# A change to a kernel

A Trainium2 kernel in Tile for eight cores. Each change is traced through the code before it is run; then its result is given, and at the end why.

## The kernel

This version passes the check below. Lines that stand in the diff are not repeated here, as marked.

~~~python
import contextlib
import numpy as np
import concourse.bass as bass
import concourse.tile as tile
from concourse import mybir
from concourse.libnrt import PhysicalAddress, get_dma_mask_from_physical, logical_to_physical_core_id
F = mybir.dt.float32
B = mybir.dt.bfloat16
U32 = mybir.dt.uint32
A = mybir.AluOpType
AF = mybir.ActivationFunctionType
X = mybir.AxisListType.X
PSUM = bass.MemoryType.PSUM
POOL = mybir.EngineType.Pool
GROUPS = [list(range(8))]
PAD = -(2.0 ** 99)
HIT = -(2.0 ** 100)
def input_shard_spec():
    c8 = ("core_a", "core_b", "hbm")
    return {
        "L0_attn_hidden_states": (("core_a", "core_b"), "hbm", None),
        "L0_attn_Wq": (c8, None),
        "L0_attn_Wo": (None, c8),
        "L0_ffn_up_w": (c8, None, None),
        "L0_ffn_down_w": (c8, None, None),
        "L0_ffn_shared_up_w": (c8, None),
        "L0_ffn_shared_down_w": (None, c8),
    }
def _phys(arm, rank):
    return logical_to_physical_core_id(arm.logical - arm.logical % 8 + rank)
def _mask(arm, src, dst):
    return get_dma_mask_from_physical(_phys(arm, src), _phys(arm, dst))
def _send(cc, arm, dst_rank, out_ap, in_ap, sem):
    pa = PhysicalAddress.from_phys(_phys(arm, dst_rank))
    cc.remote_dma(out_ap, in_ap, remote_sem=sem, pid=pa.pnc, routing_id=pa.rid,
                  dma_engine_mask=_mask(arm, arm.logical % 8, dst_rank))
def _constants():
    p = np.arange(128)
    e, rt = p // 32, p % 32
    c = {}
    c["ident"] = np.eye(128)
    c["tri"] = (p[:, None] <= p[None, :])
    same = e[:, None] == e[None, :]
    c["pre"] = same & (rt[:, None] < rt[None, :])
    c["inc"] = same & (rt[:, None] <= rt[None, :])
    c["iota"] = np.tile(np.arange(256)[None, :], (128, 1))
    c["row"] = np.stack([512 * (rt // 4) + 256 * (rt % 4 // 2), rt % 2], 1)
    cb = np.concatenate([np.asarray(v, np.float32) for v in c.values()], 1)
    cols, off = {}, 0
    for k, v in c.items():
        cols[k] = (off, v.shape[1])
        off += v.shape[1]
    f = {}
    f["slot"] = p[:, None] + 128 * np.arange(2)[None, :]
    f["trash"] = 3840.0 + p[:, None] + 128 * (np.arange(8)[None, :] % 2)
    cf = np.concatenate([np.asarray(v, np.float32) for v in f.values()], 1)
    off = 0
    for k, v in f.items():
        cols[k] = (off, v.shape[1])
        off += v.shape[1]
    return cb, cf, cols
def kernel(tc, ins, outs):
    import ml_dtypes
    nc = tc.nc
    V = nc.vector
    i = {k[3:]: v[tuple(slice(None) for _ in v.shape)] for k, v in ins.items()}
    out = outs[0][:, :, :]
    xin = i["attn_hidden_states"]
    cb_, cf_, ccol = _constants()
    ctb = nc.inline_tensor(cb_.astype(ml_dtypes.bfloat16), name="ctb")
    ctf = nc.inline_tensor(cf_, name="ctf")
    xg = nc.dram_tensor("xg", [4096, 512], B)
    dense = nc.dram_tensor("dense", [4096 + 256, 512], B)
    with contextlib.ExitStack() as st:
        sb = st.enter_context(tc.tile_pool(name="sb", bufs=1))
        wk = st.enter_context(tc.tile_pool(name="wk", bufs=2))
        ps = st.enter_context(tc.tile_pool(name="ps", bufs=1, space=PSUM))
        def trp():
            return ps.tile([128, 8, 128], B, name="tr", tag="mm", bufs=4)
        def mmp(shape):
            return ps.tile(shape, F, name="mm", tag="mm", bufs=4)
        def pair(which):
            return ps.tile([128, 2, 512], F, name="pr" + which, tag="pr" + which)
        def after(dma, ins):
            tc.add_manual_dep(dma.ins, ins.ins.name,
                              mybir.DependencyInfo(mybir.DependencyClass.Sync, mybir.DependencyReason.DATA),
                              reason="the send takes the DMA engines first")
        def transpose8(blocks, dst, eng):
            tp = trp()
            for n, b_ in enumerate(blocks):
                nc.tensor.transpose(tp[:, n, :], b_, ident)
            n = len(blocks)
            if eng == "a":
                nc.scalar.copy(dst, tp[:, 0:n, :])
            else:
                V.tensor_copy(dst, tp[:, 0:n, :])
        nc.scalar.preload_act_table_set("natural_log_exp_and_others")
# ... lines 98 to 108 stand in the diff
        la = nc.scalar.dma_start
# ... lines 110 to 133 stand in the diff
            return (csf if name in ("slot", "trash") else cst)[:, o:o + n]
        ident = C("ident")
        iota = C("iota")
        ones = sb.tile([128, 128], B, name="ones")
        V.memset(ones[:], 1.0)
        def const(v, name):
            t_ = sb.tile([128, 1], F, name=name)
            V.memset(t_[:], v)
            return t_
        eps5, eps6, neg1 = const(1e-5, "eps5"), const(1e-6, "eps6"), const(-1.0, "neg1")
        def ln_stats(src, name):
            s6 = wk.tile([128, 6], F, name=name + "6", tag="s6")
            V.bn_stats(s6[:], src)
            mv = wk.tile([128, 2], F, name=name + "mv", tag="mv")
            V.bn_aggr(mv[:], s6[:])
            rs = wk.tile([128, 1], F, name=name + "rs", tag="rs")
            nc.scalar.activation(rs[:], mv[:, 1:2], AF.Ln, bias=eps5[:])
# ... lines 151 to 157 stand in the diff
            transpose8([xn[:, t, cc * 128:cc * 128 + 128] for cc in range(4)],
                       xnT[:, :, t * 128:t * 128 + 128], "a")
# ... lines 160 to 180 stand in the diff
                transpose8([wkvn[:, n, j, cc * 128:cc * 128 + 128] for cc in (2 * a, 2 * a + 1) for j in range(4)],
                           wT[:, 2 * a:2 * a + 2, :], "av"[a])
        gwp = trp()
        for cc in range(4):
            nc.tensor.transpose(gwp[:, cc, 0:32], gwn[:, cc * 128:cc * 128 + 128], ident[0:32, 0:32])
        gwT = sb.tile([128, 4, 32], B, name="gwT")
        V.tensor_copy(gwT[:], gwp[:, 0:4, 0:32])
        bvp = mmp([128, 512])
        nc.tensor.matmul(bvp[:], lhsT=ones[0:1, :], rhs=brow[0:1, 512:1024], start=True, stop=True)
        bvb = sb.tile([128, 4, 128], F, name="bvb")
        nc.scalar.copy(bvb[:].rearrange("p g e -> p (g e)"), bvp[:])
        sk = sb.tile([128, 4, 512], B, name="sk", tag="S")
        vx = sb.tile([128, 4, 4, 129], B, name="vx", tag="T")
        nc.gpsimd.memset(vx[:, :, :, 128:129], 1.0)
        for t in range(4):
            kp = mmp([128, 512])
            for cc in range(4):
                nc.tensor.matmul(kp[:], lhsT=xnT[:, cc, t * 128:t * 128 + 128], rhs=wkT[:, cc, :], start=cc == 0, stop=False)
            nc.tensor.matmul(kp[:], lhsT=ones[0:2, :], rhs=brow[:, 0:512], start=False, stop=True)
            ek = wk.tile([128, 512], B, name="ek", tag="em")
            nc.scalar.activation(ek[:], kp[:], AF.Exp, bias=neg1[:])
            V.scalar_tensor_tensor(out=sk[:, t, :], in0=ek[:], scalar=1.0, in1=kp[:], op0=A.min, op1=A.max)
            vp = mmp([128, 512])
            for cc in range(4):
                nc.tensor.matmul(vp[:], lhsT=xnT[:, cc, t * 128:t * 128 + 128], rhs=wvT[:, cc, :], start=cc == 0, stop=cc == 3)
            V.tensor_tensor(vx[:, t, :, 0:128], vp[:].rearrange("p (g e) -> p g e", g=4), bvb[:], A.add)
        kvs = sb.tile([128, 516], B, name="kvs")
        for g2 in range(2):
            kvp = mmp([128, 2, 129])
            for gg in range(2):
                g = g2 * 2 + gg
                for t in range(4):
                    nc.tensor.matmul(kvp[:, gg, :], lhsT=sk[:, t, g * 128:g * 128 + 128], rhs=vx[:, t, g, :], start=t == 0, stop=t == 3)
            if g2:
                V.tensor_copy(kvs[:, g2 * 258:g2 * 258 + 258], kvp[:].rearrange("p g e -> p (g e)"))
            else:
                nc.scalar.copy(kvs[:, g2 * 258:g2 * 258 + 258], kvp[:].rearrange("p g e -> p (g e)"))
        kvr = sb.tile([128, 516], B, name="kvr")
        with tc.collective(replica_groups=GROUPS, shared_outs=[kvr[:]], sems=1, stream="kv") as cc_:
            (s0,) = cc_.sems
            for arm in tc.SwitchCoreId([POOL], n=128):
# ... lines 222 to 256 stand in the diff
        bq1 = sb.tile([128, 16], F, name="bq1")
        V.tensor_copy(bq[:], bqp[:, 0, 0:16])
        V.tensor_scalar(bq1[:], bq[:], 1.0, None, A.add)
        kv = sb.tile([128, 4, 129], B, name="kv")
        ksb = sb.tile([128, 4, 128], B, name="ksb")
        def qhead(h):
            qp = mmp([128, 512])
            for cc in range(4):
                nc.tensor.matmul(qp[:], lhsT=wqT[:, h, cc, :], rhs=xnT[:, cc, :], start=cc == 0, stop=cc == 3)
            eq = wk.tile([128, 512], B, name="eq", tag="eq", bufs=3)
            nc.scalar.activation(eq[:], qp[:], AF.Exp, bias=bq[:, h:h + 1])
            em = wk.tile([128, 512], B, name="em", tag="em")
            V.tensor_scalar(em[:], eq[:], 1.0, None, A.min)
            V.scalar_tensor_tensor(out=sqT[:, h, :], in0=qp[:], scalar=bq1[:, h:h + 1], in1=em[:], op0=A.add, op1=A.max)
        rr = {}
        def norm(j):
            np_ = pair("n")
            for a in range(2):
                nc.tensor.matmul(np_[:, a, :], lhsT=ksb[:, j // 2, :], rhs=sqT[:, 2 * j + a, :], start=True, stop=True)
            r = rr[j] = wk.tile([128, 2, 512], F, name="r", tag="r")
            nc.scalar.activation(r[:], np_[:], AF.Ln, bias=eps6[:])
            nc.scalar.activation(r[:], r[:], AF.Exp, scale=-1.0)
        def attend(j):
            ap_ = pair("a")
# ... lines 281 to 287 stand in the diff
                V.tensor_copy(ksb[:], kv[:, :, 128:129].broadcast_to([128, 4, 128]))
            if j < 8:
                qhead(2 * j)
                qhead(2 * j + 1)
            if AHEAD <= j < 8 + AHEAD:
                norm(j - AHEAD)
            if j > AHEAD:
                attend(j - AHEAD - 1)
        gbp = mmp([128, 2, 32])
        nc.tensor.matmul(gbp[:, 0, :], lhsT=ones[0:1, :], rhs=gbr[:], start=True, stop=True)
        for cc in range(4):
            nc.tensor.matmul(gbp[:, 1, :], lhsT=ones[:], rhs=gwT[:, cc, :], start=cc == 0, stop=cc == 3)
        gbg = sb.tile([128, 2, 32], F, name="gbg")
        V.tensor_copy(gbg[:], gbp[:])
        gb, gsum = gbg[:, 0, :], gbg[:, 1, :]
# ... lines 303 to 314 stand in the diff
        wall = sb.tile([128, 32, 4], B, name="wall")
        gsp = sb.tile([128, 4, 12], F, name="gsp")
        mkp = sb.tile([128, 4, 36], F, name="mkp")
        m8 = sb.tile([128, 2, 4, 8], F, name="m8")
        nc.gpsimd.memset(gsp[:], PAD)
        nc.gpsimd.memset(mkp[:], PAD)
        cs = sb.tile([128, 4], F, name="cs")
        xgp = xg[:, :].rearrange("(r h p b) c -> h r p (b c)", r=8, h=2, b=2)
        zps = {}
        def proj(t):
            zps[t] = pair("na"[t % 2])
            for h in range(16):
                at = sqT[:, h, t * 128:t * 128 + 128]
# ... lines 328 to 398 stand in the diff
        cw = sb.tile([128, 2, 128], B, name="cw")
        V.tensor_copy(cw[:], cwp[:])
        win = sb.tile([128, 2, 128], B, name="win")
        with tc.collective(replica_groups=GROUPS, shared_outs=[win[:]], sems=1, stream="wt") as cc_:
            (s0,) = cc_.sems
# ... lines 404 to 409 stand in the diff
        nc.tensor.matmul(cpp[:, 1:2], lhsT=C("inc"), rhs=cin[:, 127:128], start=True, stop=True)
        cpi = sb.tile([128, 2], F, name="cpi")
        V.tensor_copy(cpi[:], cpp[:])
        oa = sb.tile([128, 256], B, name="oa")
        oh = sb.tile([128, 256], B, name="oh")
        cpb = sb.tile([128, 128], B, name="cpb")
        nc.scalar.activation(cpb[:], ones[:], AF.Copy, scale=cpi[:, 0:1])
        V.tensor_scalar(oa[:], iota, cpi[:, 1:2], None, A.is_ge)
        V.scalar_tensor_tensor(out=oh[:], in0=iota, scalar=cpi[:, 0:1], in1=oa[:], op0=A.is_ge, op1=A.subtract)
# ... lines 419 to 425 stand in the diff
        for s in range(8):
            l_, pr = ohs(s)
            gp = mmp([128, 130])
            tp_ = (pr.start, 0)
            nc.tensor.matmul(gp[:, 0:128], lhsT=l_, rhs=cin[pr, :], start=True, stop=False, tile_position=tp_)
            nc.tensor.matmul(gp[:, 0:128], lhsT=l_, rhs=cpb[pr, :], start=False, stop=True, tile_position=tp_)
            nc.tensor.matmul(gp[:, 128:130], lhsT=l_, rhs=C("row")[pr, :], start=True, stop=True, tile_position=tp_)
            j1 = wk.tile([128, 128], B, name="j1", tag="j1")
            V.tensor_scalar(j1[:], gp[:, 0:128], C("slot")[:, s % 2:s % 2 + 1], 0.0, A.is_le, A.add, accum_out=il[:, s:s + 1])
            V.tensor_scalar(rowf[:, s:s + 1], il[:, s:s + 1], 2.0, gp[:, 128:129], A.mult, A.add)
# ... lines 436 to 508 stand in the diff
                    nc.tensor.matmul(sp, lhsT=ident, rhs=part[:, t // 2, r_, (t % 2) * 512:(t % 2) * 512 + 512], start=False, stop=r_ == 7)
# ... lines 510 to 526 stand in the diff
~~~

## The check

Each version is built for the chip and then run in the instruction-level simulator with its race detector on. The run must end, and the outputs must be finite and agree with the reference within bounds. A version can fail by a data race, a semaphore race, a deadlock, NaN or inf, wrong values, a read of memory that it has not written, or a refusal by the build. The simulator fills memory that was never written with NaN and refuses most reads of bytes that still belong to an earlier tile. Tile gives a tile its slot at its first write; tiles of one tag take their slots in the order in which the code first writes them, while other ready work may be reordered; a deadlock over slots is found when the kernel is built.

## Change 1, to the kernel above

~~~diff
--- before.py
+++ after.py
@@ -98,11 +98,19 @@
         x = sb.tile([128, 4, 512], B, name="x")
         cst = sb.tile([128, cb_.shape[1]], B, name="cst")
         csf = sb.tile([128, cf_.shape[1]], F, name="csf")
-        wqn = sb.tile([128, 2, 512], B, name="wqn")
-        wkvn = sb.tile([128, 2, 4, 512], B, name="wkvn", tag="XE")
-        won = sb.tile([128, 4, 256], B, name="won")
-        sun = sb.tile([128, 512], B, name="sun")
-        sdn = sb.tile([128, 4, 128], B, name="sdn")
+        early = sb.tile([128, 16384], B, name="early", tag="FIN")
+        def part_of(o, cnt, pat=None, **kw):
+            ap = early[:, o:o + cnt]
+            return ap.rearrange(pat, **kw) if pat else ap
+        xnT = part_of(0, 2048, "p (a f) -> p a f", a=4)
+        wkvn = part_of(2048, 4096, "p (n a f) -> p n a f", n=2, a=4)
+        wkv = part_of(6144, 4096, "p (n a f) -> p n a f", n=2, a=4)
+        wqs = part_of(10240, 1024)
+        won = part_of(11264, 1024, "p (a f) -> p a f", a=4)
+        sun = part_of(12288, 512)
+        sdn = part_of(12800, 512, "p (a f) -> p a f", a=4)
+        wqn = part_of(13312, 1024, "p (a f) -> p a f", a=2)
+        xT = part_of(14336, 2048, "p (t a f) -> p t a f", t=4, a=4)
         eun = sb.tile([128, 4, 2, 512], B, name="eun", tag="HS")
         edn = sb.tile([128, 4, 4, 256], B, name="edn", tag="YE")
         ld = nc.sync.dma_start
@@ -110,24 +118,24 @@
         for t in range(4):
             ld(out=x[:, t, :], in_=xin[0, t * 128:(t + 1) * 128, :])
         la(out=cst[:], in_=ctb[:])
-        la(out=wqn[:], in_=i["attn_Wq"].rearrange("(h p) c -> p h c", p=128))
+        la(out=wqn, in_=i["attn_Wq"].rearrange("(h p) c -> p h c", p=128))
+        gwn = sb.tile([32, 512], B, name="gwn")
+        la(out=gwn[:], in_=i["ffn_gate_w"])
         ld(out=wkvn[:, 0], in_=i["attn_Wk"].rearrange("(j p) c -> p j c", p=128))
         ld(out=wkvn[:, 1], in_=i["attn_Wv"].rearrange("(j p) c -> p j c", p=128))
         brow = sb.tile([2, 1024], B, name="brow")
         nc.gpsimd.memset(brow[:, 0:512], 1.0)
         bqn = sb.tile([16, 128], B, name="bqn")
         gbr = sb.tile([1, 32], B, name="gbr")
-        gwn = sb.tile([32, 512], B, name="gwn")
         nc.gpsimd.dma_start(out=brow[0:1, 0:512], in_=i["attn_bk"].unsqueeze(0))
         nc.gpsimd.dma_start(out=brow[0:1, 512:1024], in_=i["attn_bv"].unsqueeze(0))
-        nc.gpsimd.dma_start(out=gwn[:], in_=i["ffn_gate_w"])
-        ld(out=won[:], in_=i["attn_Wo"].rearrange("(o p) e -> p o e", p=128))
-        ld(out=sun[:], in_=i["ffn_shared_up_w"])
-        ld(out=sdn[:], in_=i["ffn_shared_down_w"].rearrange("(o p) e -> p o e", p=128))
+        ld(out=won, in_=i["attn_Wo"].rearrange("(o p) e -> p o e", p=128))
+        ld(out=sun, in_=i["ffn_shared_up_w"])
+        ld(out=sdn, in_=i["ffn_shared_down_w"].rearrange("(o p) e -> p o e", p=128))
         nc.gpsimd.dma_start(out=bqn[:], in_=i["attn_bq"].rearrange("(h d) -> h d", d=128))
         nc.gpsimd.dma_start(out=gbr[:], in_=i["ffn_bias_corr"].unsqueeze(0))
         nc.gpsimd.dma_start(out=csf[:], in_=ctf[:])
-        zero = sb.tile([128, 1088], B, name="zero")
+        zero = sb.tile([128, 544], B, name="zero")
         nc.gpsimd.memset(zero[:], 0.0)
         def C(name):
             o, n = ccol[name]
@@ -151,7 +159,6 @@
             nc.scalar.activation(rs[:], rs[:], AF.Exp, scale=-0.5)
             return mv, rs
         xn = sb.tile([128, 4, 512], B, name="xn", tag="N")
-        xnT = sb.tile([128, 4, 512], B, name="xnT")
         def ln1(t):
             mv, rs = ln_stats(x[:, t, :], f"l1{t}")
             V.tensor_scalar(xn[:, t, :], x[:, t, :], mv[:, 0:1], rs[:], A.subtract, A.mult)
@@ -160,21 +167,21 @@
         big = sb.tile([128, 16384], B, name="big", tag="BIG")
         sqT = big[:, 0:8192].rearrange("p (h f) -> p h f", h=16)
         wqT = big[:, 8192:16384].rearrange("p (h c f) -> p h c f", h=16, c=4)
-        wqs = sb.tile([128, 1024], B, name="wqs")
+        for t in range(4):
+            transpose8([x[:, t, cc * 128:cc * 128 + 128] for cc in range(4)], xT[:, t], "a")
         ln1(0)
         transpose8([wqn[:, h, cc * 128:cc * 128 + 128] for h in range(2) for cc in range(4)],
-                   wqs[:].rearrange("p (h f) -> p h f", f=128), "v")
+                   wqs.rearrange("p (h f) -> p h f", f=128), "v")
         wqd = big[:, 8192:16384].rearrange("p (r f) -> p r f", r=8)
         with tc.collective(replica_groups=GROUPS, shared_outs=[wqd], sems=1, stream="wq") as cc_:
             (s0,) = cc_.sems
-            inc = cc_.remote_dma_broadcast_einops(wqd, wqs[:], remote_sem=s0, repeat="R p f -> S p R f")
+            inc = cc_.remote_dma_broadcast_einops(wqd, wqs, remote_sem=s0, repeat="R p f -> S p R f")
             wq_sent = cc_.last_trigger
             cc_.wait_inc(s0, inc, acquire=[wqd])
         after(ld(out=eun[:], in_=i["ffn_up_w"].rearrange("e (h p) d -> p e h d", p=128)), wq_sent)
         after(ld(out=edn[:], in_=i["ffn_down_w"].rearrange("e (o p) h -> p e o h", p=128)), wq_sent)
         for t in range(1, 4):
             ln1(t)
-        wkv = sb.tile([128, 2, 4, 512], B, name="wkv", tag="X1")
         wkT, wvT = wkv[:, 0], wkv[:, 1]
         for n, wT in ((0, wkT), (1, wvT)):
             for a in range(2):
@@ -222,35 +229,41 @@
                 r_ = arm.logical % 8
                 _send(cc_, arm, r_ ^ 1, kvr[:], kvs[:], s0)
                 cc_.wait_inc(s0, _mask(arm, r_ ^ 1, r_).bit_count(), acquire=[kvr[:]])
-        wst = sb.tile([128, 8, 2176], B, name="wst")
-        wos = sb.tile([128, 2176], B, name="wos")
+        wst = sb.tile([128, 8, 1152], B, name="wst", tag="WO")
+        sst = sb.tile([128, 8, 1024], B, name="sst")
+        wos = sb.tile([128, 1152], B, name="wos")
+        sos = sb.tile([128, 1024], B, name="sos")
         transpose8([won[:, ob, h * 128:h * 128 + 128] for h in range(2) for ob in range(4)],
                    wos[:, 0:1024].rearrange("p (h f) -> p h f", f=128), "v")
         transpose8([sun[:, cc * 128:cc * 128 + 128] for cc in range(4)] + [sdn[:, ob, :] for ob in range(4)],
-                   wos[:, 1024:2048].rearrange("p (h f) -> p h f", f=128), "a")
+                   sos[:].rearrange("p (h f) -> p h f", f=128), "a")
         wgp = mmp([128, 2, 32])
         for h in range(2):
             for ob in range(4):
                 nc.tensor.matmul(wgp[:, h, :], lhsT=won[:, ob, h * 128:h * 128 + 128], rhs=gwT[:, ob, :], start=ob == 0, stop=ob == 3)
-        wgo = wos[:, 2048:2176].rearrange("p (h a f) -> p h a f", h=2, a=2)
+        wgo = wos[:, 1024:1152].rearrange("p (h a f) -> p h a f", h=2, a=2)
         V.tensor_copy(wgo[:, :, 0, :], wgp[:])
         V.tensor_tensor(wgo[:, :, 1, :], wgp[:], wgo[:, :, 0, :], A.subtract)
         with tc.collective(replica_groups=GROUPS, shared_outs=[wst[:]], sems=1, stream="wo") as cc_:
             (s0,) = cc_.sems
             inc = cc_.remote_dma_broadcast_einops(wst[:], wos[:], remote_sem=s0, repeat="R p f -> S p R f")
+            cc_.wait_inc(s0, inc, acquire=[wst[:]])
+        with tc.collective(replica_groups=GROUPS, shared_outs=[sst[:]], sems=1, stream="sh") as cc_:
+            (s0,) = cc_.sems
+            inc = cc_.remote_dma_broadcast_einops(sst[:], sos[:], remote_sem=s0, repeat="R p f -> S p R f")
             wo_sent = cc_.last_trigger
-            cc_.wait_inc(s0, inc, acquire=[wst[:]])
-        dflat = dense[:, :].rearrange("(a b) c -> a (b c)", b=34).rearrange("a (n f) -> a n f", n=16)
+            cc_.wait_inc(s0, inc, acquire=[sst[:]])
+        dflat = dense[:, :].rearrange("(a b) c -> a (b c)", b=34).rearrange("a (n f) -> a n f", n=32)
         for n in range(4):
-            after(ld(out=dflat[:, 4 * n:4 * n + 4, :], in_=zero[:].unsqueeze(1).broadcast_to([128, 4, 1088])), wo_sent)
+            after(ld(out=dflat[:, 8 * n:8 * n + 8, :], in_=zero[:].unsqueeze(1).broadcast_to([128, 8, 544])), wo_sent)
         def woT(h):
             return wst[:, h // 2, (h % 2) * 512:(h % 2) * 512 + 512]
         def wg(h):
-            return wst[:, h // 2, 2048 + (h % 2) * 64:2048 + (h % 2) * 64 + 64]
+            return wst[:, h // 2, 1024 + (h % 2) * 64:1024 + (h % 2) * 64 + 64]
         def suT(hb, cc):
-            return wst[:, hb, 1024 + cc * 128:1024 + cc * 128 + 128]
+            return sst[:, hb, cc * 128:cc * 128 + 128]
         def sdT(hb):
-            return wst[:, hb, 1536:2048]
+            return sst[:, hb, 512:1024]
         bqp = trp()
         nc.tensor.transpose(bqp[:, 0, 0:16], bqn[:], ident[0:16, 0:16])
         bq = sb.tile([128, 16], F, name="bq")
@@ -281,7 +294,7 @@
             for a in range(2):
                 nc.tensor.matmul(ap_[:, a, :], lhsT=kv[:, j // 2, 0:128], rhs=sqT[:, 2 * j + a, :], start=True, stop=True)
             V.tensor_tensor(sqT[:, 2 * j:2 * j + 2, :], ap_[:], rr[j][:], A.mult)
-        AHEAD = 2
+        AHEAD = 1
         for j in range(8 + AHEAD + 1):
             if j == AHEAD:
                 V.tensor_tensor(kv[:].rearrange("p g e -> p (g e)"), kvs[:], kvr[:], A.add)
@@ -303,12 +316,10 @@
         lxp = mmp([128, 4, 32])
         lx = sb.tile([128, 4, 32], F, name="lx")
         for t in range(4):
-            xT = wk.tile([128, 4, 128], B, name="xT", tag="xT")
-            transpose8([x[:, t, cc * 128:cc * 128 + 128] for cc in range(4)], xT[:], "a")
             for cc in range(4):
-                nc.tensor.matmul(lxp[:, t, :], lhsT=xT[:, cc, :], rhs=gwT[:, cc, :], start=cc == 0, stop=cc == 3)
+                nc.tensor.matmul(lxp[:, t, :], lhsT=xT[:, t, cc, :], rhs=gwT[:, cc, :], start=cc == 0, stop=cc == 3)
         V.tensor_copy(lx[:], lxp[:])
-        x1 = sb.tile([128, 4, 512], F, name="x1", tag="X1")
+        x1 = sb.tile([128, 4, 512], F, name="x1")
         x1n = sb.tile([128, 4, 512], B, name="x1n", tag="S")
         x1T = sb.tile([128, 4, 512], B, name="x1T", tag="T")
         mall = sb.tile([128, 32, 4], B, name="mall")
@@ -328,71 +339,158 @@
                 nc.tensor.matmul(zps[t][:, 0, :], lhsT=at, rhs=woT(h), start=h == 0, stop=h == 15)
                 last = nc.tensor.matmul(zps[t][:, 1, 0:64], lhsT=at, rhs=wg(h), start=h == 0, stop=h == 15)
             return last
-        def post(t):
+        def norms(t):
             zp, lz = zps[t][:, 0, :], zps[t][:, 1, 0:64]
-            mv, rs = ln_stats(zp, f"l2{t}")
             u = x1[:, t, :]
+            st_ = {}
+            def stats(src, k):
+                s6 = wk.tile([128, 6], F, name=f"s6{k}{t}", tag="s6")
+                V.bn_stats(s6[:], src)
+                yield
+                mv = wk.tile([128, 2], F, name=f"mv{k}{t}", tag="mv" + k)
+                V.bn_aggr(mv[:], s6[:])
+                rs = wk.tile([128, 1], F, name=f"rs{k}{t}", tag="rs" + k)
+                nc.scalar.activation(rs[:], mv[:, 1:2], AF.Ln, bias=eps5[:])
+                nc.scalar.activation(rs[:], rs[:], AF.Exp, scale=-0.5)
+                st_[k] = mv, rs
+                yield
+            yield from stats(zp, "a")
+            mv, rs = st_["a"]
             V.scalar_tensor_tensor(out=u, in0=zp, scalar=rs[:], in1=x[:, t, :], op0=A.mult, op1=A.add)
-            mv2, rs2 = ln_stats(u, f"l3{t}")
+            yield
+            yield from stats(u, "b")
+            mv2, rs2 = st_["b"]
             lg = wk.tile([128, 32], F, name="lg", tag="lg")
             V.scalar_tensor_tensor(out=lg[:], in0=lz[:, 0:32], scalar=rs[:], in1=lx[:, t, :], op0=A.mult, op1=A.add)
+            yield
             V.scalar_tensor_tensor(out=lg[:], in0=lz[:, 32:64], scalar=rs[:], in1=lg[:], op0=A.mult, op1=A.add)
+            yield
             V.scalar_tensor_tensor(out=lg[:], in0=gsum, scalar=mv2[:, 0:1], in1=lg[:], op0=A.mult, op1=A.subtract)
-            ex = wk.tile([128, 32], F, name="ex", tag="ex")
-            nc.scalar.activation(ex[:], lg[:], AF.Exp, scale=rs2[:])
+            nc.scalar.activation(exs[:, t, :], lg[:], AF.Exp, scale=rs2[:])
+            yield
             nr = wk.tile([128, 1], F, name="nr", tag="nr")
             V.scalar_tensor_tensor(out=nr[:], in0=mv2[:, 0:1], scalar=-1.0, in1=rs2[:], op0=A.mult, op1=A.mult)
             nc.scalar.activation(x1n[:, t, :], u, AF.Identity, scale=rs2[:], bias=nr[:])
+            yield
             V.tensor_tensor(cs[:, t:t + 1], mv[:, 0:1], rs[:], A.mult)
+            yield
+        def route(t):
+            ex = exs[:, t, :]
             sc = wk.tile([128, 32], F, name="sc", tag="sc")
-            V.tensor_scalar(ex[:], ex[:], 1.0, None, A.add)
-            V.reciprocal(sc[:], ex[:])
+            V.tensor_scalar(ex, ex, 1.0, None, A.add)
+            yield
+            V.reciprocal(sc[:], ex)
+            yield
             scc = wk.tile([128, 32], F, name="scc", tag="scc")
             V.tensor_tensor(scc[:], sc[:], gb, A.add)
+            yield
             v4 = scc[:].rearrange("p (g k) -> p g k", k=4)
             mx = wk.tile([128, 8, 2], F, name="mx", tag="mx")
             sm = wk.tile([128, 8, 2], F, name="sm", tag="sm")
             V.tensor_tensor(mx[:], v4[:, :, 0:2], v4[:, :, 2:4], A.max)
             V.tensor_tensor(sm[:], v4[:, :, 0:2], v4[:, :, 2:4], A.add)
+            yield
             ga = wk.tile([128, 8], F, name="ga", tag="ga")
             gm = wk.tile([128, 8], F, name="gm", tag="gm")
             V.tensor_tensor(ga[:], mx[:, :, 0], mx[:, :, 1], A.add)
             V.tensor_tensor(gm[:], sm[:, :, 0], sm[:, :, 1], A.max)
+            yield
             V.tensor_tensor(gsp[:, t, 0:8], ga[:], gm[:], A.max)
+            yield
             V.max(m8[:, 0, t, :], gsp[:, t, :])
+            yield
             V.memset(m8[:, 0, t, 4:8], PAD)
+            yield
             gr = wk.tile([128, 12], F, name="gr", tag="gr")
             V.match_replace(gr[:], m8[:, 0, t, :], gsp[:, t, :], HIT)
+            yield
             V.scalar_tensor_tensor(out=mkp[:, t, 0:32].rearrange("p (g k) -> p g k", k=4),
                                    in0=gr[:, 0:8].unsqueeze(2).broadcast_to([128, 8, 4]), scalar=HIT,
                                    in1=v4, op0=A.is_equal, op1=A.mult)
+            yield
             V.max(m8[:, 1, t, :], mkp[:, t, :])
+            yield
             V.memset(m8[:, 1, t, 4:8], PAD)
+            yield
             mr = wk.tile([128, 36], F, name="mr", tag="mr")
             V.match_replace(mr[:], m8[:, 1, t, :], mkp[:, t, :], HIT)
+            yield
             w = wk.tile([128, 32], F, name="w", tag="w")
             ss = wk.tile([128, 2], F, name="ss", tag="ss")
             V.scalar_tensor_tensor(out=w[:], in0=mr[:, 0:32], scalar=HIT, in1=sc[:], op0=A.is_equal, op1=A.mult, accum_out=ss[:, 0:1])
             V.tensor_scalar(mall[:, :, t], mr[:, 0:32], HIT, None, A.is_equal)
+            yield
             V.tensor_scalar(ss[:, 0:1], ss[:, 0:1], 1e-20, None, A.add)
+            yield
             V.reciprocal(ss[:, 1:2], ss[:, 0:1])
-            return V.tensor_scalar(wall[:, :, t], w[:], ss[:, 1:2], 2.5, A.mult, A.mult)
+            yield
+            V.tensor_scalar(wall[:, :, t], w[:], ss[:, 1:2], 2.5, A.mult, A.mult)
+            yield
+        def together(*gens):
+            gens = list(gens)
+            while gens:
+                for g in list(gens):
+                    if next(g, gens) is gens:
+                        gens.remove(g)
         def spread(a):
             with tc.collective(replica_groups=GROUPS, shared_outs=[xg[:, :]], sems=1, stream=f"xg{a}") as cc_:
                 (s0,) = cc_.sems
                 inc = cc_.remote_dma_broadcast_einops(xgp[a], x1n[:, 2 * a:2 * a + 2, :].rearrange("p t c -> p (t c)"), remote_sem=s0,
                                                       repeat="R p f -> S R p f", exact_deps=True)
                 cc_.wait_inc(s0, inc, acquire=[xgp[a]])
+        exs = sb.tile([128, 4, 32], F, name="exs")
+        euT = sb.tile([128, 4, 2, 4, 128], B, name="euT")
+        edT = sb.tile([128, 4, 2, 512], B, name="edT")
+        xx = sb.tile([128, 8192], B, name="xx", tag="WO")
+        xe = xx[:, 0:4096].rearrange("p (s f) -> p s f", s=8)
+        xeT = xx[:, 4096:8192].rearrange("p (e c f) -> p e c f", e=4, c=4)
+        hs = sb.tile([128, 8, 512], B, name="hs", tag="HS")
+        def blocks(n):
+            e = n // 2
+            tp = trp()
+            if n % 2 == 0:
+                src = [eun[:, e, hb, cc * 128:cc * 128 + 128] for hb in range(2) for cc in range(4)]
+                dst = euT[:, e, :, :, :].rearrange("p h c f -> p (h c) f")
+            else:
+                src = [edn[:, e, ob, hb * 128:hb * 128 + 128] for hb in range(2) for ob in range(4)]
+                dst = edT[:, e, :, :].rearrange("p h (o f) -> p (h o) f", f=128)
+            for k, b_ in enumerate(src):
+                nc.tensor.transpose(tp[:, k, :], b_, ident)
+            return lambda: nc.scalar.copy(dst, tp[:])
+        def share_up(hb):
+            up = mmp([128, 512])
+            for cc in range(4):
+                nc.tensor.matmul(up[:], lhsT=suT(hb, cc), rhs=x1T[:, cc, :], start=cc == 0, stop=cc == 3)
+            rl = wk.tile([128, 512], B, name="rl2", tag="em")
+            nc.scalar.activation(rl[:], up[:], AF.Relu)
+            V.scalar_tensor_tensor(out=hs[:, hb, :], in0=up[:], scalar=0.0, in1=rl[:], op0=A.max, op1=A.mult)
+        st.enter_context(tc.manual_schedule(engines={mybir.EngineType.PE, mybir.EngineType.Activation, mybir.EngineType.DVE}))
         proj(0)
         proj(1)
-        post(0)
+        together(norms(0))
         proj(2)
-        post(1)
+        together(norms(1), route(0))
         spread(0)
-        last_proj = proj(3)
-        post(2)
-        last_route = post(3)
+        proj(3)
+        together(norms(2), route(1))
+        cp_ = [blocks(n) for n in range(4)]
+        n3, r2 = norms(3), route(2)
+        for _ in range(3):
+            next(n3)
+            next(r2)
+        cp_[0]()
+        together(n3, r2)
         spread(1)
+        cp_[1]()
+        cp_.append(blocks(4))
+        cp_[2]()
+        cp_.append(blocks(5))
+        cp_[3]()
+        cp_.append(blocks(6))
+        cp_[4]()
+        cp_.append(blocks(7))
+        cp_[5]()
+        together(route(3))
         cwp = mmp([128, 2, 128])
         nc.tensor.matmul(cwp[:, 0, :], lhsT=mall[:].rearrange("p e t -> p (e t)"), rhs=C("tri"), start=True, stop=True)
         nc.tensor.matmul(cwp[:, 1, :], lhsT=wall[:].rearrange("p e t -> p (e t)"), rhs=ident, start=True, stop=True)
@@ -404,6 +502,10 @@
             inc = cc_.remote_dma_broadcast_einops(win[:].rearrange("p a f -> p (a f)"), cw[:].rearrange("p a f -> p (a f)"), remote_sem=s0,
                                                   rearrange="R (S e t) f -> S (e R t) f", sizes=dict(e=4, t=4))
             cc_.wait_inc(s0, inc, acquire=[win[:]])
+        cp_[6]()
+        cp_[7]()
+        for t in range(4):
+            transpose8([x1n[:, t, cc * 128:cc * 128 + 128] for cc in range(4)], x1T[:, :, t * 128:t * 128 + 128], "a")
         cin, wsl = win[:, 0, :], win[:, 1, :]
         cpp = mmp([128, 2])
         nc.tensor.matmul(cpp[:, 0:1], lhsT=C("pre"), rhs=cin[:, 127:128], start=True, stop=True)
@@ -419,7 +521,6 @@
         il = sb.tile([128, 8], F, name="il")
         rowf = sb.tile([128, 8], F, name="rowf")
         gidx = sb.tile([128, 8], U32, name="gidx")
-        xe = sb.tile([128, 8, 512], B, name="xe", tag="XE")
         def ohs(s):
             e, hf = s // 2, s % 2
             return oh[32 * e:32 * e + 32, hf * 128:hf * 128 + 128], slice(32 * e, 32 * e + 32)
@@ -436,73 +537,83 @@
             V.tensor_tensor(gidx[:, s:s + 1], rowf[:, s:s + 1], gp[:, 129:130], A.add)
             nc.gpsimd.indirect_dma_start(out=xe[:, s, :], out_offset=None, in_=xg[:, :],
                                          in_offset=bass.IndirectOffsetOnAxis(ap=gidx[:, s:s + 1], axis=0))
+        share_up(0)
+        share_up(1)
         ws = sb.tile([128, 8], F, name="ws")
-        for s in range(8):
-            l_, pr = ohs(s)
-            gq = mmp([128, 128])
-            nc.tensor.matmul(gq[:], lhsT=l_, rhs=wsl[pr, :], start=True, stop=True, tile_position=(pr.start, 0))
-            j2 = wk.tile([128, 128], F, name="j2", tag="j2")
-            V.scalar_tensor_tensor(out=j2[:], in0=iota[:, 0:128], scalar=il[:, s:s + 1], in1=gq[:], op0=A.is_equal, op1=A.mult, accum_out=ws[:, s:s + 1])
+        for e in range(4):
+            gq = mmp([128, 2, 128])
+            for hf in range(2):
+                s = 2 * e + hf
+                l_, pr = ohs(s)
+                nc.tensor.matmul(gq[:, hf, :], lhsT=l_, rhs=wsl[pr, :], start=True, stop=True, tile_position=(pr.start, 0))
+                j2 = wk.tile([128, 128], F, name="j2", tag="j2")
+                V.scalar_tensor_tensor(out=j2[:], in0=iota[:, 0:128], scalar=il[:, s:s + 1], in1=gq[:, hf, :], op0=A.is_equal, op1=A.mult, accum_out=ws[:, s:s + 1])
         inv = sb.tile([128, 8], F, name="inv")
         sidx = sb.tile([128, 8], U32, name="sidx")
         V.tensor_scalar(inv[:], il[:], 128.0, None, A.is_ge)
         V.tensor_tensor(inv[:], inv[:], C("trash"), A.mult)
         V.tensor_tensor(sidx[:], inv[:], gidx[:], A.add)
-        euT = sb.tile([128, 4, 2, 4, 128], B, name="euT")
-        edT = sb.tile([128, 4, 2, 512], B, name="edT")
-        with tc.issue_after(last_proj.ins):
-            for e in range(4):
-                transpose8([eun[:, e, hb, cc * 128:cc * 128 + 128] for hb in range(2) for cc in range(4)],
-                           euT[:, e, :, :, :].rearrange("p h c f -> p (h c) f"), "a")
-                transpose8([edn[:, e, ob, hb * 128:hb * 128 + 128] for hb in range(2) for ob in range(4)],
-                           edT[:, e, :, :].rearrange("p h (o f) -> p (h o) f", f=128), "a")
-        xeT = sb.tile([128, 4, 4, 256], B, name="xeT")
-        ht = sb.tile([128, 4, 2, 256], B, name="ht")
+        share_up(2)
+        ht = sb.tile([128, 4, 2, 256], B, name="ht", tag="N")
         ye = sb.tile([128, 8, 512], B, name="ye", tag="YE")
-        for e in range(4):
+        def fetch(e):
             for hf in range(2):
                 transpose8([xe[:, e * 2 + hf, cc * 128:cc * 128 + 128] for cc in range(4)],
                            xeT[:, e, :, hf * 128:hf * 128 + 128], "va"[hf])
+        def up_e(e):
             hp = mmp([128, 2, 256])
             for hb in range(2):
                 for cc in range(4):
                     nc.tensor.matmul(hp[:, hb, :], lhsT=euT[:, e, hb, cc, :], rhs=xeT[:, e, cc, :], start=cc == 0, stop=cc == 3)
-            rl = wk.tile([128, 2, 256], B, name="rl", tag="rl")
+            rl = wk.tile([128, 2, 256], B, name="rl", tag="em")
             nc.scalar.activation(rl[:], hp[:], AF.Relu)
             V.scalar_tensor_tensor(out=ht[:, e, :, :], in0=hp[:], scalar=0.0, in1=rl[:], op0=A.max, op1=A.mult)
+        def down_e(e):
+            yp = pair("na"[e % 2])
+            first = None
             for hf in range(2):
                 s = e * 2 + hf
-                yp = mmp([128, 512])
                 for hb in range(2):
-                    nc.tensor.matmul(yp[:], lhsT=ht[:, e, hb, hf * 128:hf * 128 + 128], rhs=edT[:, e, hb, :], start=hb == 0, stop=hb == 1)
-                nc.scalar.activation(ye[:, s, :], yp[:], AF.Copy, scale=ws[:, s:s + 1])
-                nc.gpsimd.indirect_dma_start(out=dense[:, :], out_offset=bass.IndirectOffsetOnAxis(ap=sidx[:, s:s + 1], axis=0),
-                                             in_=ye[:, s, :], in_offset=None, compute_op=A.add)
+                    nc.tensor.matmul(yp[:, hf, :], lhsT=ht[:, e, hb, hf * 128:hf * 128 + 128], rhs=edT[:, e, hb, :], start=hb == 0, stop=hb == 1)
+                nc.scalar.activation(ye[:, s, :], yp[:, hf, :], AF.Copy, scale=ws[:, s:s + 1])
+                sc_ = nc.gpsimd.indirect_dma_start(out=dense[:, :], out_offset=bass.IndirectOffsetOnAxis(ap=sidx[:, s:s + 1], axis=0),
+                                                   in_=ye[:, s, :], in_offset=None, compute_op=A.add)
+                if hf:
+                    tc.declare_no_dep(sc_.ins, first.ins, reason="the two halves of an expert hold different tokens")
+                first = sc_
+        fetch(0)
+        share_up(3)
+        up_e(0)
+        fetch(1)
+        share_up(4)
+        up_e(1)
+        down_e(0)
+        fetch(2)
+        share_up(5)
+        up_e(2)
+        down_e(1)
+        fetch(3)
+        share_up(6)
+        up_e(3)
+        down_e(2)
+        share_up(7)
+        down_e(3)
+        spp = [pair("n"), pair("a")]
+        sps = []
+        for t in range(4):
+            sp = spp[t // 2][:, t % 2, :]
+            for hb in range(8):
+                nc.tensor.matmul(sp, lhsT=hs[:, hb, t * 128:t * 128 + 128], rhs=sdT(hb), start=hb == 0, stop=False)
+            sps.append(sp)
         part = sb.tile([128, 2, 8, 1024], B, name="part", tag="BIG")
         dv = dense[0:4096, :].rearrange("(s h p b) c -> h s p (b c)", s=8, h=2, b=2)
         with tc.collective(replica_groups=GROUPS, shared_outs=[part[:]], sems=2, stream="rs") as cc_:
             for a in range(2):
                 inc = cc_.remote_dma_broadcast_einops(part[:, a], dv[a], remote_sem=cc_.sems[a], rearrange="R S p f -> S p R f")
                 cc_.wait_inc(cc_.sems[a], inc, acquire=[part[:, a]])
-        for t in range(4):
-            transpose8([x1n[:, t, cc * 128:cc * 128 + 128] for cc in range(4)], x1T[:, :, t * 128:t * 128 + 128], "a")
-        hs = sb.tile([128, 8, 512], B, name="hs", tag="HS")
-        for hb in range(8):
-            up = mmp([128, 512])
-            for cc in range(4):
-                nc.tensor.matmul(up[:], lhsT=suT(hb, cc), rhs=x1T[:, cc, :], start=cc == 0, stop=cc == 3)
-            rl = wk.tile([128, 512], B, name="rl2", tag="rl")
-            nc.scalar.activation(rl[:], up[:], AF.Relu)
-            nc.gpsimd.tensor_tensor(hs[:, hb, :], rl[:], rl[:], A.mult)
-        sps = []
-        spp = [pair("n"), pair("a")]
-        for t in range(4):
-            sp = spp[t // 2][:, t % 2, :]
-            for hb in range(8):
-                nc.tensor.matmul(sp, lhsT=hs[:, hb, t * 128:t * 128 + 128], rhs=sdT(hb), start=hb == 0, stop=False)
-            sps.append(sp)
+        fin = early[:].rearrange("p (r f) -> p r f", r=8)
         ov = out.rearrange("b s c -> (b s) c").rearrange("(r t p) c -> t p r c", t=4, p=128)
-        with tc.collective(replica_groups=GROUPS, shared_outs=[wst[:, 1:8, 0:2048]], sems=4, stream="out") as cc_:
+        with tc.collective(replica_groups=GROUPS, shared_outs=[fin[:, 1:8, :]], sems=4, stream="out") as cc_:
             for t in range(4):
                 sp = sps[t]
                 for r_ in range(8):
@@ -510,17 +621,17 @@
                 mv, rs = ln_stats(sp, f"l4{t}")
                 nm = wk.tile([128, 1], F, name="nm", tag="nm")
                 V.tensor_tensor(nm[:], mv[:, 0:1], rs[:], A.mult)
+                zz = wk.tile([128, 512], F, name="zz", tag="r")
+                V.scalar_tensor_tensor(out=zz[:], in0=sp, scalar=rs[:], in1=x1[:, t, :], op0=A.mult, op1=A.add)
                 V.scalar_tensor_tensor(out=nm[:], in0=nm[:], scalar=-1.0, in1=cs[:, t:t + 1], op0=A.mult, op1=A.subtract)
-                zz = wk.tile([128, 512], F, name="zz", tag="zz")
-                V.scalar_tensor_tensor(out=zz[:], in0=sp, scalar=rs[:], in1=x1[:, t, :], op0=A.mult, op1=A.add)
                 cols = slice(t * 512, t * 512 + 512)
-                nc.scalar.activation(wst[:, 0, cols], zz[:], AF.Identity, bias=nm[:])
+                nc.scalar.activation(fin[:, 0, cols], zz[:], AF.Identity, bias=nm[:])
                 for arm in tc.SwitchCoreId([POOL], n=128):
                     r_ = arm.logical % 8
                     if r_:
-                        _send(cc_, arm, 0, wst[:, r_, cols], wst[:, 0, cols], cc_.sems[t])
+                        _send(cc_, arm, 0, fin[:, r_, cols], fin[:, 0, cols], cc_.sems[t])
                     else:
                         if t == 0:
-                            cc_.wait_entry_barrier(synchronizes=[wst[:, 1:8, 0:2048]])
-                        cc_.wait_inc(cc_.sems[t], sum(_mask(arm, k, 0).bit_count() for k in range(1, 8)), acquire=[wst[:, 1:8, cols]])
-                nc.sync.dma_start(out=ov[t], in_=wst[:, :, cols])
+                            cc_.wait_entry_barrier(synchronizes=[fin[:, 1:8, :]])
+                        cc_.wait_inc(cc_.sems[t], sum(_mask(arm, k, 0).bit_count() for k in range(1, 8)), acquire=[fin[:, 1:8, cols]])
+                nc.sync.dma_start(out=ov[t], in_=fin[:, :, cols])
~~~

### Trace

1. The diff, hunk by hunk.
   - Loads: `early` [128,16384] B (tag FIN) replaces `wqn`, `wkvn`, `won`, `sun`, `sdn`, and later `xnT`, `wkv`, `wqs`, `xT`. The `gwn` load moves from the gpsimd queue to the scalar queue. `zero` shrinks to 544 columns.
   - Setup: four x transposes into `xT` precede `ln1(0)`.
   - `wst` splits into `wst` [128,8,1152] (tag WO) and `sst`, with a new stream "sh". `dflat` gets n=32.
   - `AHEAD` becomes 1. `x1` loses tag X1.
   - `post` becomes the generators `norms` and `route`. `manual_schedule` covers PE, Activation and DVE. `blocks` holds mm banks open.
   - `xx` (tag WO) holds `xe` and `xeT`. `hs` (tag HS), `ht` (tag N) and `ye` (tag YE) reuse old slots.
   - `gq` pairs the halves. `down_e` uses the pair banks and `declare_no_dep`. `share_up` squares on V.
   - The output gathers in `fin`, a view of `early`.

2. Map of `early`: 0 xnT, 2048 wkvn, 6144 wkv, 10240 wqs, 11264 won, 12288 sun, 12800 sdn, 13312 wqn, 14336 xT, end 16384. No gap and no overlap. Does `nc.sync.dma_start(out=ov[t], in_=fin[:, :, cols])` read unwritten bytes on cores 1 to 7, where `fin[:, 1:8]` receives no sends? Each of the nine parts is fully written by a load or by a transpose copy, and `fin` is the same tile. The bytes are stale but finite and owned. Closed.

3. Can the sends into core 0's `fin[:, 1:8, :]` meet late reads of `early`? The last early reader is the `lxp` matmul on `xT`, long before the end. `shared_outs=[fin[:, 1:8, :]]` and `wait_entry_barrier(synchronizes=[fin[:, 1:8, :]])` name exactly the range sent. `wqs` is the source of a remote broadcast and lies in block 5. Its receivers pass `wait_inc(s0, inc, acquire=[wqd])` before any Q projection, so its bytes were read before any core can reach the out sends.

4. `la(out=gwn[:], in_=i["ffn_gate_w"])` leaves the software queue. The Trainium skill says a cast during DMA needs GpSimd, so the question is whether this load casts. The dtype line is not printed. `gwn` is bf16, and `wgo` keeps a high and a low part of `wgp`, which would make little sense if the gate weight were already rounded from fp32. `csf` is F from F and also went through gpsimd, so that queue was not a sign of a cast. `wqn`, also bf16, loads on the same scalar queue. Closed as probable.

5. Arithmetic of the split. `wgo = wos[:, 1024:1152]` is 2·2·32 = 128 columns, and `wg(h)` starts at 1024 or 1088. `suT` covers 0 to 511 and `sdT` 512 to 1023 of `sst`, matching sun then sdn in `sos`. `dflat` rows hold 34·512 = 17408 = 32·544, and four trips of 8 cover all 32. Space: about 77 KB goes (wst 34816, xeT 8192, XE 8192, xnT, zz and others) against about 68 KB added, so the total shrinks.

6. `AHEAD = 1`: range(10). j=0 runs heads 0,1. j=1 forms `kv`, then heads 2,3 and `norm(0)`. j=2 runs `norm(1)` then `attend(0)`. j=8 runs `norm(7)`, `attend(6)`; j=9 runs `attend(7)`. Two `r` tiles live against two slots. `ksb` is written before `norm(0)`.

7. Fixed order: does a slot wait point forward in code? The pair banks: `zps[2]` reuses tag prn after `together(norms(0))`, and `zps[3]` reuses pra after `together(norms(1), route(0))`. `route` reads no PSUM. wk tags: `norms(t+2)` reuses `mva`, `rsa`, `lg` after `norms(t)` is exhausted. Three `next(n3)` calls reach the yield after `u`, and `together` continues from there. `next(g, gens) is gens` ends each generator, since a yield gives None.

8. mm has four slots. `blocks(0..3)` take all four. `cp_[0]()` frees one; no mm tile lies in `norms` or `route`. `cp_[1]` is followed by `blocks(4)`, whose slot `cp_[0]` freed; then `blocks(5)` after `cp_[2]`, `blocks(6)` after `cp_[3]`, `blocks(7)` after `cp_[4]`. `cp_[5]()` leaves blocks 6 and 7 uncopied, so `cwp` takes the slot of block 4. The x1T transposes come after `cp_[6]()` and `cp_[7]()`. No first write needs a copy that stands later in the order. Banks: 4 + 2 + 2 = 8.

9. Slot reuse in SBUF. `xx` (16384 bytes) follows `wst` (18432 bytes): its first write is a gather, the last `wst` reader is `proj(3)`, and a tile release carries that wait. `hs` follows `eun`, last read by `blocks(6)`, and its first write is in `share_up(0)`. `ye` follows `edn`, last read by `blocks(7)`. `ht` (4096 bytes) follows `xn`. `exs` is created before the first `norms` runs, and each `exs[:, t, :]` is written before `route(t)`.

10. New operands. `V.scalar_tensor_tensor(out=hs[:, hb, :], in0=up[:], scalar=0.0, in1=rl[:], ...)` has one PSUM input and computes relu times relu; it needs `rl`, so the ACT read of the bank precedes it. `gq` puts both halves of one expert in one bank with the same row tile; each is a single start/stop matmul on other columns, so the bit clearing the Trainium skill describes harms no open sum. V's read of half 0 and PE's write of half 1 are ordered by the same-bank tracking. In the final sums each `sp` fills one whole bank, so the four open groups do not clear each other.

11. `tc.declare_no_dep(sc_.ins, first.ins, ...)` lets two accumulating scatters overlap. The Trainium skill warns that accumulates on the same bytes lose data. Real rows: slots 0 to 127 and 128 to 255 of one expert are different tokens. Empty slots: a zero one-hot gives il = 128, gidx = 256, and sidx = 3840 + 256 + p + 128·(s % 2), so half 0 uses 4096..4223 and half 1 uses 4224..4351, inside 4352 rows. The rows are disjoint. Expert e+1's first half reuses 4096..4223 and can hold tokens of either half of expert e, so it must follow both scatters of expert e. Only the edge inside a pair is dropped; whether the tracker keeps edges to both earlier writers is not printed. That stays an open risk, not a finding.

12. Tail. `spp` reuses prn after `down_e(2)` and pra after `down_e(3)`, both earlier in PE and ACT order. `part` follows `big`, last read by `proj(3)`. `zz` on tag `r` fits its 4096-byte slots. `nm` is still formed from `mv`, `rs` and `cs` before the bias use. The new "sh" stream has its own semaphore and its own `wait_inc` on `sst`.

13. Weighing: no printed line fails. The riskiest new access is the pair of overlapping scatters, closed within the pair by the two disjoint trash ranges and by distinct tokens; across experts it rests on the remaining dependency edges. If something fails, a race on `dense` is likeliest, and after that the cast question of step 4. The forecast is that the version passes.

Verdict before the run: it passes the check (chance of passing: 74 in 100).

### Result

The version passed the check.

## Why change 1 passed

A near version read memory that it had not written, or went out of bounds:

~~~text
concourse.bass_interp.WorkerFailure: Worker process crashed during simulation: 2 (exit code 1), 4 (exit code 1), 6 (exit code 1), 7 (exit code 1), 8 (exit code 1)
Worker 2 raised RuntimeError: Attempt to read data for sbuf tensor fin_1846 (id: 224) accessed memory that's potentially conflicting with
- early_107 (line 101, id: 9)
(The other workers' errors are in this exception's `raised`, and on stderr.)
~~~

From that version to this one:

~~~diff
--- before.py
+++ after.py
@@ -612,5 +612,5 @@
                 inc = cc_.remote_dma_broadcast_einops(part[:, a], dv[a], remote_sem=cc_.sems[a], rearrange="R S p f -> S p R f")
                 cc_.wait_inc(cc_.sems[a], inc, acquire=[part[:, a]])
-        fin = sb.tile([128, 8, 2048], B, name="fin", tag="FIN")
+        fin = early[:].rearrange("p (r f) -> p r f", r=8)
         ov = out.rearrange("b s c -> (b s) c").rearrange("(r t p) c -> t p r c", t=4, p=128)
         with tc.collective(replica_groups=GROUPS, shared_outs=[fin[:, 1:8, :]], sems=4, stream="out") as cc_:
~~~

The easiest place to break was the output store `nc.sync.dma_start(out=ov[t], in_=fin[:, :, cols])`, which reads all eight parts of `fin` on every core. `shared_outs=[fin[:, 1:8, :]]` is filled only on core 0. Every other core writes `fin[:, 0, cols]` and sends it, so its parts 1 to 7 hold whatever stood there before.

The line that keeps this right is `fin = early[:].rearrange("p (r f) -> p r f", r=8)`: `fin` is the same tile as `early`, whose 16384 columns were all written by the first loads and by the transposes into `xnT`, `wkv`, `wqs` and `xT`. The stale bytes are finite and belong to the tile being read.

The near version made a new tile on the same tag, `fin = sb.tile([128, 8, 2048], B, name="fin", tag="FIN")`. Its message says that a read of `fin_1846` touched memory "potentially conflicting with" `early_107`: the bytes still belonged to the earlier tile. The message names the two tiles but not the instruction. The code reads `fin` in two places only: the send of `fin[:, 0, cols]`, which the activation has just written, and the store of all eight parts. So the refused read is the store, on a core whose parts 1 to 7 received nothing. The rule comes from the check's text: most reads of bytes that still belong to an earlier tile are refused.

The trace in hindsight. The forecast was right. Step 2 decided it: it asked whether the store reads unwritten parts on the cores that receive nothing, and closed on `fin` being the same tile as `early`. Step 4 (whether the `gwn` load casts) rested on an unprinted dtype, and step 11 on whether the tracker keeps the edges from both earlier scatters to the next expert's first; the pass settles that the build accepts the load and that the detector reported no race on `dense` in this run, and nothing about the chip. The totals in step 5 hold: about 77 KB removed against about 68 KB added.

To carry over. When a gather buffer takes over an earlier tile's bytes and some cores fill only part of it, check whether a later read covers the unfilled part there, and whether those bytes belong to the same tile or to an earlier one.
